# A change to a kernel

A Trainium2 kernel in raw Bass. Each change is traced through the code before it is run; then its result is given, and at the end why.

## The inputs

The reference program's inputs, by name, type and shape:

~~~text
L0_attn_x: float32 [1, 2048, 256]
L0_attn_q_a_w: float32 [682, 256]
L0_attn_q_a_ln: float32 [682]
L0_attn_q_b_w: float32 [2048, 682]
L0_attn_kv_a_w: float32 [96, 256]
L0_attn_kv_a_ln: float32 [32]
L0_attn_kv_b_w: float32 [3072, 32]
L0_attn_o_w: float32 [256, 2048]
L0_ffn_gate_w: float32 [256, 32]
L0_ffn_w_gate: float32 [32, 256, 176]
L0_ffn_w_up: float32 [32, 256, 176]
L0_ffn_w_down: float32 [32, 176, 256]
L0_ffn_sw_gate: float32 [256, 352]
L0_ffn_sw_up: float32 [256, 352]
L0_ffn_sw_down: float32 [352, 256]
L0_c: float32 [1, 256]
L0_wmod: float32 [256, 1536]
~~~

## The kernel

This version passes the check below. Parts that the changes do not touch are left out, as marked.

~~~python
from contextlib import ExitStack
import numpy as np
import concourse.bass as bass
from concourse import mybir
F32 = mybir.dt.float32
F32R = mybir.dt.float32r
I32 = mybir.dt.int32
U32 = mybir.dt.uint32
ALU = mybir.AluOpType
ACT = mybir.ActivationFunctionType
AX = mybir.AxisListType
ds = bass.ds
P = 128
S = 2048
D = 256
T = S // P
DK = D // P
H = 16
ROPE = 64
HALF = ROPE // 2
C = 32
QK = 128
V = 128
KA = ROPE + C
KS = KA + 1
QR = 682
RT = -(-QR // P)
RL = QR - (RT - 1) * P
HC = H * C
QC = 512
E = 32
TOPK = 6
GROUPS = 4
EPG = E // GROUPS
M = 176
MH = M // 2
SH = 2 * M
SLOT_TILES = S * TOPK // P + E
TILES = SLOT_TILES + 2 * T
STEPS_V = 4 * 4 + 2
SCALE = float(1.0 / np.sqrt(np.float32(QK)))
STEPS = 32
CP = 64
class Chain:
    def __init__(self, engine, semaphore):
        self.engine, self.semaphore, self.before, self.now = engine, semaphore, 0, 0
    def __call__(self, instruction):
        instruction.then_inc(self.semaphore, 1)
        self.now += 1
        self.engine.wait_ge(self.semaphore, self.before + self.now)
    def enter(self, i, each):
        self.start, self.each = self.before + self.now, each
        self.before, self.now = self.start + i * each, 0
    def leave(self, end, unit=1):
        assert self.now == self.each * unit, (self.now, self.each, unit)
        self.before, self.now = self.start + end * self.each, 0
def program(nc, a, out):
    top = ExitStack()
    with top:
        def sb(stack, name, cols, dt=F32, parts=P):
            return stack.enter_context(nc.sbuf_tensor(name, [parts, cols], dt))
# ... lines 62 to 67 left out
        slots_dram = nc.dram_tensor("expert_rows", [SLOT_TILES * P + S, D], F32, kind="Internal").ap()
        done_dram = nc.dram_tensor("expert_out", [TILES * P, D], F32, kind="Internal").ap()
# ... lines 70 to 81 left out
def mods_and_weights(nc, a, x, ident, ones, mod, wov, hT, weff, caug, cosq, sinq, k_hi, k_lo, slots_dram, cbar):
    st = ExitStack()
    with st:
        def sb(name, cols, dt=F32):
            return st.enter_context(nc.sbuf_tensor(name, [P, cols], dt))
        def pb(name, banks=1):
            return st.enter_context(nc.psum_tensor(name, [P, 512 * banks], F32))
        def sem(name):
            return st.enter_context(nc.semaphore(name))
# ... lines 91 to 162 left out
        NLW = 9
        @block.sync
        def _(sp):
            sp.sem_inc(a_mm, 2)
            sp.dma_start(x[:, :].rearrange("p (t d) -> p t d", t=T),
                         a["x"].rearrange("(t p) d -> p t d", p=P)).then_inc(ld_x, 16)
            sp.dma_start(ccol[:, 0:DK], a["c"]).then_inc(ld_mod, 16)
            sp.dma_start(wmod.rearrange("p (k n) -> p k n", k=DK),
                         a["wmod"].rearrange("(k p) n -> p k n", p=P)).then_inc(ld_mod, 16)
            sp.dma_start(wqaT[:, :].rearrange("p (k n) -> p k n", k=DK),
                         a["wqaT"].rearrange("(k p) n -> p k n", p=P)).then_inc(ld_w, 16)
            sp.dma_start(wkvT[:, :].rearrange("p (k n) -> p k n", k=DK),
                         a["wkvT"].rearrange("(k p) n -> p k n", p=P)).then_inc(ld_w, 16)
            sp.dma_start(lnkv[:, :], a["lnkv"]).then_inc(ld_w, 16)
            sp.dma_start(cosq[0:ROPE, :], a["cos"]).then_inc(ld_w, 16)
            sp.dma_start(sinq[0:ROPE, :], a["sin"]).then_inc(ld_w, 16)
            sp.dma_start(wqa[:, 0:(RT - 1) * D].rearrange("p (k n) -> p k n", n=D),
                         a["wqa"][0:(RT - 1) * P, :].rearrange("(k p) n -> p k n", p=P)).then_inc(ld_w, 16)
            sp.dma_start(wqa[0:RL, (RT - 1) * D:RT * D], a["wqa"][(RT - 1) * P:QR, :]).then_inc(ld_w, 16)
            sp.dma_start(lnq[:, :], a["lnq"]).then_inc(ld_w, 16)
            sp.dma_start(woT, a["woT"]).then_inc(ld_w, 16)
            sp.dma_start(wv, a["wv"]).then_inc(fold_ready, 16)
            sp.wait_ge(consts, 4)
            sp.dma_start(fold[ROPE:P, :].rearrange("p (h n) -> p h n", h=H)[:, :, ROPE:KA],
                         a["wk"].rearrange("p (h n) -> p h n", h=H)).then_inc(fold_ready, 16)
            with sp.Fori(0, H // 2) as trip_no:
                h = trip_no * 2
                for u in range(2):
                    sp.wait_ge(a_mm, h + u + 1)
                    sp.dma_start(wqb[:, u * QR:(u + 1) * QR],
                                 a["wqb"][:, ds((h + u) * QR, QR)]).then_inc(ld_qb[u], 16)
        @block.gpsimd
        def _(gp):
            step = Chain(gp, pool)
            step(gp.memset(ident[:, :], 0.0))
            step(gp.affine_select(out=ident[:, :], in_=ident[:, :], compare_op=ALU.not_equal, fill=1.0,
                                  base=0, pattern=[[-1, P]], channel_multiplier=1))
            step(gp.memset(ones[:, :], 1.0))
            step(gp.memset(zeros, 0.0))
            step(gp.memset(k_hi[KA:KS, :].bitcast(F32), 1.0))
            step(gp.memset(k_lo[KA:KS, :].bitcast(F32), 0.0))
            step(gp.memset(fold[:, :], 0.0))
            step(gp.memset(caug[:, :], 0.0))
            step(gp.memset(caug[:, :].rearrange("p (t n) -> p t n", t=T)[:, :, C:C + 1], 1.0))
            step(gp.tensor_copy(fold[0:ROPE, :].rearrange("p (h n) -> p h n", h=H)[:, :, 0:ROPE],
                                ident[0:ROPE, 0:ROPE].rearrange("p (h n) -> p h n", h=1).to_broadcast([ROPE, H, ROPE])))
            gp.sem_inc(consts, 4)
            rows = slots_dram.rearrange("(n p r) d -> n p (r d)", p=P, r=2)
            with gp.Fori(0, SLOT_TILES // 2) as n:
                gp.dma_start(rows[ds(n, 1), :, :].rearrange("a p n -> (a p) n"), zeros).then_inc(zeroed, 16)
            gp.wait_ge(zeroed, 16 * (SLOT_TILES // 2))
        @block.scalar
        def _(act):
            act.wait_ge(ld_mod, 32)
            act.activation(ccol[:, DK:2 * DK], ccol[:, 0:DK], ACT.Exp, scale=-1.0).then_inc(exp_c, 1)
            act.wait_ge(var_ready, 1)
            act.activation(rstd[:, :], tmp16[:, 0:T], ACT.Sqrt).then_inc(rstd_ready, 1)
            with act.Fori(0, T // 2) as trip_no:
                t = trip_no * 2
                for u in range(2):
                    act.wait_ge(ht_mm, t + u + 3)
                    act.wait_ge(kv_mm, t + u + 1)
                    act.copy(hTb[:, u * D:(u + 1) * D], pt[u][:, 0:D]).then_inc(ht_ready, 1)
                    act.copy(hT[:, :].rearrange("p (k s) -> p k s", k=DK)[:, :, ds((t + u) * P, P)],
                             pt[u][:, 0:D].rearrange("p (k s) -> p k s", k=DK)).then_inc(ht_ready, 1)
                    act.wait_ge(kv_mm, t + u + 3)
                    for c in range(2):
                        act.activation(pw[u][:, c * 512:c * 512 + 341], pw[u][:, c * 512:c * 512 + 341], ACT.Square,
                                       accum_out=ssq[:, ds((t + u) * 3 + c, 1)])
                    act.wait_ge(kv_ready, t + u + 3)
                    act.activation(junk[:, ds((t + u) * C, C)], ckv[:, ds((t + u) * KA + ROPE, C)], ACT.Square,
                                   accum_out=ssq[:, ds((t + u) * 3 + 2, 1)]).then_inc(squares_ready, 1)
            act.wait_ge(sums_ready, 2)
            act.activation(rq[:, :], tmp16[:, 0:T], ACT.Sqrt).then_inc(roots_ready, 1)
            act.activation(rc[:, :], tmp16[:, T:2 * T], ACT.Sqrt).then_inc(roots_ready, 1)
        @block.vector
        def _(v):
# ... lines 240 to 255 left out
            var = mv[:, :].rearrange("p (t n) -> p t n", n=2)[:, :, 1]
            v.tensor_scalar(tmp16[:, 0:T], var, 1e-5, None, ALU.add).then_inc(var_ready, 1)
            for c in range(3):
                v.wait_ge(mod_mm, c + 1)
# ... lines 260 to 273 left out
            with v.Fori(0, T // 2) as trip_no:
                t = trip_no * 2
                step.enter(t, 2)
                for u in range(2):
# ... lines 278 to 281 left out
                    step(v.tensor_tensor(hb, hb, mod[:, D:2 * D], ALU.mult))
                    v.tensor_tensor(hb, hb, mod[:, 0:D], ALU.add).then_inc(h_ready, 1)
                for u in range(2):
                    v.wait_ge(kv_mm, t + u + 3)
# ... lines 286 to 289 left out
            step(v.tensor_tensor(tmp16[:, 0:T], s3[:, :, 0], s3[:, :, 1], ALU.add))
            v.tensor_scalar(tmp16[:, 0:T], tmp16[:, 0:T], 1.0 / QR, 1e-6, ALU.mult, ALU.add).then_inc(sums_ready, 1)
            v.tensor_scalar(tmp16[:, T:2 * T], s3[:, :, 2], 1.0 / C, 1e-6, ALU.mult, ALU.add).then_inc(sums_ready, 1)
            v.wait_ge(roots_ready, 2)
            step(v.reciprocal(rq[:, :], rq[:, :]))
# ... lines 295 to 440 left out
def attention(nc, hT, weff, caug, cosq, sinq, k_hi, k_lo, ident, cbar):
    st = ExitStack()
    with st:
        def sb(name, cols, dt=F32):
            return st.enter_context(nc.sbuf_tensor(name, [P, cols], dt))
        def pb(name, cols=QC):
            return st.enter_context(nc.psum_tensor(name, [P, cols], F32))
        def sem(name):
            return st.enter_context(nc.semaphore(name))
# ... lines 450 to 475 left out
        vec = sem("vec")
        def beside(first, last):
            at = {s: [] for s in range(STEPS)}
            if not first:
                at[0].append(("copy", 1))
                at[1].append(("turn", 1))
            at[16].append(("copy", 0))
            at[17].append(("turn", 0))
            if not last:
                for c in range(4):
                    at[2 + c].append(("project", c))
                    at[28 + c].append(("row", c))
                for n in range(4 * T):
                    at[6 + (n * 21) // (4 * T)].append(("max", n))
            return at
        ALONE = [("project", c) for c in range(4)] + [("max", n) for n in range(4 * T)] + [("row", c) for c in range(4)]
        def x_use(h, what, last=False):
            kind, c = what
            if h is None:
                return {"project": 0, "row": 4}[kind] + c
            if last:
                return 10 * h + {1: 7, 0: 8}[c]
            return 10 * h + {"turn": {1: 7, 0: 12}.get(c), "project": 8 + c, "row": 13 + c}[kind]
        block = st.enter_context(nc.Block())
        @block.gpsimd
        def _(gp):
            for u in range(2):
                gp.memset(q_lo[u][KA:KS, :].bitcast(F32), 0.0).then_inc(zero_rows, 1)
                gp.wait_ge(zero_rows, u + 1)
            w3 = weff[:, :].rearrange("p (k n) -> p k n", k=DK)
            with gp.Fori(0, H // 2) as trip_no:
                h = trip_no * 2
                for u in range(2):
                    gp.wait_ge(q_ready, 4 * (h + u) + 1)
                    gp.tensor_copy(wq[u][:, :].rearrange("p (k n) -> p k n", k=DK),
                                   w3[:, :, ds((h + u) * KA, KA)]).then_inc(wq_ready, 1)
        @block.scalar
        def _(act):
            with act.Fori(0, H) as h:
                for s in range(STEPS):
                    n = h * STEPS + s
                    act.wait_ge(s_mm, n + 1)
                    act.wait_ge(o_mm, n + 1)
                    act.activation(prob[s % 4][:, :], p_s[s % 2][:, :], ACT.Exp, scale=SCALE).then_inc(p_ready, 1)
        @block.vector
        def _(v):
            step = Chain(v, vec)
            def project(c, g, u, use):
                tok = slice(c * QC, (c + 1) * QC)
                v.wait_ge(x_mm, use + 1)
                v.wait_ge(q_ready, 4 * g + c + 5)
                step(v.tensor_tensor(q_raw[0:KA, :], p_x[0:KA, :], cosq[0:KA, tok], ALU.mult))
                step(v.tensor_tensor(rot[HALF:ROPE, :], p_x[0:HALF, :], sinq[0:HALF, tok], ALU.mult))
                v.tensor_tensor(rot[0:HALF, :], p_x[HALF:ROPE, :], sinq[HALF:ROPE, tok], ALU.mult).then_inc(x_used, 1)
                v.wait_ge(x_used, use + 2)
                step(v.tensor_tensor(q_raw[0:ROPE, :], q_raw[0:ROPE, :], rot[0:ROPE, :], ALU.add))
                step(v.tensor_copy(q_hi[u][0:KA, tok], q_raw[0:KA, :]))
                v.tensor_tensor(q_lo[u][0:KA, tok], q_raw[0:KA, :], q_hi[u][0:KA, tok].bitcast(F32),
                                ALU.subtract).then_inc(q_ready, 1)
            def maximum(n, g):
                v.wait_ge(max_mm, 64 * g + n + 1)
                v.tensor_reduce(maxes[:, n:n + 1], p_m[n % 2][:, :], AX.X, ALU.max).then_inc(max_used, 1)
                if n == 4 * T - 1:
                    v.wait_ge(max_used, 64 * g + n + 3)
                    v.tensor_reduce(maxneg[:, :], maxes[:, :].rearrange("p (t c) -> p t c", c=4), AX.X, ALU.max,
                                    negate=True).then_inc(neg_ready, 1)
                    v.wait_ge(neg_ready, g + 1)
            def row(c, u, use):
                v.wait_ge(x_mm, use + 1)
                v.tensor_copy(q_hi[u][KA:KS, c * QC:(c + 1) * QC], p_x[KA:KS, :]).then_inc(x_used, 1)
            def copy_out(half, h):
                v.wait_ge(o_mm, STEPS * h + 16 * half + 16 + 4)
                v.tensor_copy(att_t[:, :], p_o[:, :]).then_inc(o_copied, 1)
            def turn(half, h, use):
                v.wait_ge(x_mm, use + 1)
                src = p_x[:, :].rearrange("p (b s n) -> p b s n", b=4, s=2)
                r = recip[:, :].rearrange("p (b s n) -> p b s n", b=4, s=2)
                step(v.reciprocal(r, src[:, :, :, C:C + 1]))
                dst = cbar[:, half * 8 * HC:(half + 1) * 8 * HC].rearrange("p (s b n) -> p b s n", s=2, b=4)
                v.tensor_tensor(dst[:, :, :, ds(h * C, C)], src[:, :, :, 0:C], r.to_broadcast([P, 4, 2, C]),
                                ALU.mult).then_inc(x_used, 1)
                v.wait_ge(x_used, use + 2)
            def head(h, u, first=False, last=False):
                for s, todo in beside(first, last).items():
                    for what in todo:
                        kind, c = what
                        if kind == "project":
                            project(c, h + 1, 1 - u, x_use(h, what))
                        elif kind == "max":
                            maximum(c, h + 1)
                        elif kind == "row":
                            row(c, 1 - u, x_use(h, what))
                        elif kind == "copy":
                            copy_out(c, h - c)
                        else:
                            turn(c, h - c, x_use(h, what, last))
# ... lines 572 to 591 left out
        def _(pe):
            for s, n in ((x_used, 1), (q_ready, 5), (max_used, 2), (p_ready, 2), (o_mm, 4), (o_copied, 1)):
                pe.sem_inc(s, n)
            def project(c, g, u, use):
                pe.wait_ge(wq_ready, g + 1)
                pe.wait_ge(x_used, use + 1)
                for k in range(DK):
                    last = pe.matmul(p_x[0:KA, :], wq[u][:, k * KA:(k + 1) * KA],
                                     hT[:, k * S + c * QC:k * S + (c + 1) * QC], start=(k == 0), stop=(k == DK - 1))
                last.then_inc(x_mm, 1)
            def maximum(n, g, u):
                j, kc = n // 4, n % 4
                if kc == 0:
                    pe.wait_ge(q_ready, 4 * g + j // 4 + 6)
                pe.wait_ge(max_used, 64 * g + n + 1)
                pe.matmul(p_m[n % 2][:, :], q_hi[u][0:KA, j * P:(j + 1) * P], k_hi[0:KA, kc * QC:(kc + 1) * QC],
                          start=True, stop=True).then_inc(max_mm, 1)
            def row(c, g, use):
                pe.wait_ge(neg_ready, g + 1)
                pe.wait_ge(x_used, use + 1)
                for j in range(4):
                    last = pe.matmul(p_x[KA:KS, j * P:(j + 1) * P], maxneg[:, 4 * c + j:4 * c + j + 1], ident[:, :],
                                     start=True, stop=True)
                last.then_inc(x_mm, 1)
            def turn(half, h, use):
                pe.wait_ge(o_copied, 2 * h + half + 2)
                pe.wait_ge(x_used, use + 1)
                for b in range(4):
                    last = pe.transpose(p_x[:, b * P:(b + 1) * P], att_t[:, b * P:(b + 1) * P], ident[:, :])
                last.then_inc(x_mm, 1)
            def scores(s, h, u, rows_from):
                half, kt = s // 16, s % 16
                n = STEPS * h + s
                if kt == 0:
                    pe.wait_ge(x_used, rows_from + 2 * half + 3)
                pe.wait_ge(p_ready, n + 1)
                keys = slice(kt * P, (kt + 1) * P)
                for part, (kk, qq) in enumerate(((k_hi, q_hi), (k_hi, q_lo), (k_lo, q_hi))):
                    for j in range(2):
                        c = 2 * half + j
                        last = pe.matmul(p_s[s % 2][:, j * QC:(j + 1) * QC], kk[0:KS, keys],
                                         qq[u][0:KS, c * QC:(c + 1) * QC], start=(part == 0), stop=(part == 2))
                last.then_inc(s_mm, 1)
            def weigh(s, h):
                half, kt = s // 16, s % 16
                n = STEPS * h + s
                pe.wait_ge(p_ready, n + 3)
                if kt == 0:
                    pe.wait_ge(o_copied, 2 * h + half + 1)
                for j in range(2):
                    last = pe.matmul(p_o[j * CP:(j + 1) * CP, :], caug[:, kt * CP:(kt + 1) * CP],
                                     prob[s % 4][:, j * QC:(j + 1) * QC], start=(kt == 0), stop=(kt == 15))
                last.then_inc(o_mm, 1)
            def head(h, u, rows_from, first=False, last=False):
                for s, todo in beside(first, last).items():
                    scores(s, h, u, rows_from)
                    if s:
                        weigh(s - 1, h)
                    elif not first:
                        weigh(STEPS - 1, h - 1)
                    for what in todo:
                        kind, c = what
                        if kind == "project":
                            project(c, h + 1, 1 - u, x_use(h, what))
                        elif kind == "max":
                            maximum(c, h + 1, 1 - u)
                        elif kind == "row":
                            row(c, h + 1, x_use(h, what))
                        elif kind == "turn":
                            turn(c, h - c, x_use(h, what, last))
            pe.wait_ge(zero_rows, 2)
            for kind, c in ALONE:
                if kind == "project":
                    project(c, 0, 0, x_use(None, (kind, c)))
                elif kind == "max":
                    maximum(c, 0, 0)
# ... lines 668 to 677 left out
def ffn(nc, a, x, ident, mod, wov, cbar, slots_dram, done_dram, out):
    outer = ExitStack()
    with outer:
        def keep(name, cols, dt=F32):
            return outer.enter_context(nc.sbuf_tensor(name, [P, cols], dt))
# ... lines 683 to 693 left out
def project_out(nc, x, ident, mod, wov, cbar, mv, rstd):
    st = ExitStack()
    with st:
        def sb(name, cols, dt=F32):
            return st.enter_context(nc.sbuf_tensor(name, [P, cols], dt))
        def sem(name):
            return st.enter_context(nc.semaphore(name))
# ... lines 701 to 705 left out
        p_t = [st.enter_context(nc.psum_tensor(f"p_t{n}", [P, HC], F32)) for n in range(2)]
        p_y = [st.enter_context(nc.psum_tensor(f"p_y{n}", [P, D], F32)) for n in range(2)]
# ... lines 708 to 710 left out
        y_mm = sem("y_mm")
        y_used = sem("y_used")
        vec = sem("vec2")
# ... lines 714 to 718 left out
        def _(gp):
            with gp.Fori(0, T // 2) as trip_no:
                t = trip_no * 2
                for u in range(2):
                    gp.wait_ge(ct_mm, t + u + 1)
                    gp.tensor_copy(cst[u][:, :], cbar[:, ds((t + u) * HC, HC)]).then_inc(c_ready, 1)
        @block.scalar
        def _(act):
            with act.Fori(0, T // 2) as trip_no:
                t = trip_no * 2
                for u in range(2):
                    act.wait_ge(ct_mm, t + u + 3)
                    act.wait_ge(y_mm, t + u + 1)
                    act.copy(ctb[u][:, :], p_t[u][:, :]).then_inc(ct_ready, 1)
            act.wait_ge(var_ready, 1)
            act.activation(rstd[:, :], var[:, :], ACT.Sqrt).then_inc(root_ready, 1)
        @block.vector
        def _(v):
            step = Chain(v, vec)
            with v.Fori(0, T // 2) as trip_no:
                t = trip_no * 2
                step.enter(t, 1)
                for u in range(2):
                    xt = x[:, ds((t + u) * D, D)]
                    v.wait_ge(y_mm, t + u + 3)
                    v.tensor_tensor(gated[:, :], p_y[u][:, :], mod[:, 2 * D:3 * D], ALU.mult).then_inc(y_used, 1)
                    v.wait_ge(y_used, t + u + 3)
                    step(v.tensor_tensor(xt, xt, gated[:, :], ALU.add))
            step.leave(T, 2)
            with v.Fori(0, T) as t:
                v.bn_stats(stats[:, ds(t * 6, 6)], x[:, ds(t * D, D)]).then_inc(stats_ready, 1)
            v.wait_ge(stats_ready, T)
            for t in range(T):
                last = v.bn_aggr(mv[:, t * 2:(t + 1) * 2], stats[:, t * 6:(t + 1) * 6])
            step(last)
            v.tensor_scalar(var[:, :], mv[:, :].rearrange("p (t n) -> p t n", n=2)[:, :, 1], 1e-5, None,
                            ALU.add).then_inc(var_ready, 1)
            v.wait_ge(root_ready, 1)
            step(v.reciprocal(rstd[:, :], rstd[:, :]))
        @block.tensor
        def _(pe):
            for s in (ct_mm, ct_ready, y_mm, y_used):
                pe.sem_inc(s, 2)
            with pe.Fori(0, T // 2) as trip_no:
                t = trip_no * 2
                for u in range(2):
                    pe.wait_ge(c_ready, t + u + 1)
                    pe.wait_ge(ct_ready, t + u + 1)
                    for g in range(4):
                        last = pe.transpose(p_t[u][:, g * P:(g + 1) * P], cst[u][:, g * P:(g + 1) * P], ident[:, :])
                    last.then_inc(ct_mm, 1)
                    pe.wait_ge(ct_ready, t + u + 3)
                    pe.wait_ge(y_used, t + u + 1)
                    for g in range(4):
                        last = pe.matmul(p_y[u][:, :], ctb[u][:, g * P:(g + 1) * P], wov[:, g * D:(g + 1) * D],
                                         start=(g == 0), stop=(g == 3))
                    last.then_inc(y_mm, 1)
def route(nc, a, x, ident, mod, mv, rstd, hall, weight, slot, slot_out, tile_expert, slots_dram):
    st = ExitStack()
    with st:
        def sb(name, cols, dt=F32):
            return st.enter_context(nc.sbuf_tensor(name, [P, cols], dt))
        def sem(name):
            return st.enter_context(nc.semaphore(name))
        PADG = 16
        PADE = E + 8
# ... lines 785 to 806 left out
        before = sb("before", (T + 1) * E)
# ... lines 808 to 815 left out
        p_t = [st.enter_context(nc.psum_tensor(f"p_tn{n}", [P, D], F32)) for n in range(2)]
        p_l = [st.enter_context(nc.psum_tensor(f"p_l{n}", [P, E], F32)) for n in range(2)]
        p_pos = st.enter_context(nc.psum_tensor("p_pos", [P, T * E], F32))
        p_cnt = st.enter_context(nc.psum_tensor("p_cnt", [P, E], F32))
# ... lines 820 to 826 left out
        exped = sem("exped3")
# ... lines 828 to 832 left out
        vec = sem("vec3")
# ... lines 834 to 836 left out
        def _(sp):
            for k in range(DK):
                sp.dma_start(gate[:, k * E:(k + 1) * E], a["gate"][k * P:(k + 1) * P, :]).then_inc(ld, 16)
            sp.dma_start(lower[:, :], a["lower"]).then_inc(ld, 16)
            sp.dma_start(thresholds[:, :], a["thresholds"]).then_inc(ld, 16)
            sp.dma_start(numbers[:, :], a["numbers"]).then_inc(ld, 16)
            sp.wait_ge(kept, T + 2)
            sp.dma_start(slots_dram[SLOT_TILES * P:SLOT_TILES * P + S, :].rearrange("(t p) d -> p t d", p=P),
                         hall[:, :].rearrange("p (t d) -> p t d", t=T)).then_inc(stored, 16)
            sp.wait_ge(stored, 16)
        @block.gpsimd
        def _(gp):
            step = Chain(gp, pool)
            step(gp.memset(ones[:, :], 1.0))
            step(gp.memset(gpad[:, :].rearrange("p (t n) -> p t n", t=T)[:, :, GROUPS:8], -1.0))
            step(gp.memset(gpad[:, :].rearrange("p (t n) -> p t n", t=T)[:, :, 8:PADG], 2.0))
            step(gp.memset(gkey[:, :], 2.0))
            step(gp.memset(ekey[:, :], 2.0))
            step(gp.memset(tsum[:, 0:T], float(E)))
            step(gp.memset(tsum[:, T:2 * T], float(E + 1)))
            step(gp.memset(before[:, 0:E], 0.0))
            gp.memset(epad[:, :].rearrange("p (t n) -> p t n", t=T)[:, :, E:PADE], 2.0).then_inc(pads, 1)
            gp.wait_ge(pads, 1)
            with gp.Fori(0, T // 2) as trip_no:
                t = trip_no * 2
                for u in range(2):
                    gp.wait_ge(h_ready, t + u + 1)
                    gp.tensor_copy(hall[:, ds((t + u) * D, D)], hb[u][:, :]).then_inc(kept, 1)
        @block.scalar
        def _(act):
            with act.Fori(0, T // 2) as trip_no:
                t = trip_no * 2
                for u in range(2):
                    act.wait_ge(t_mm, t + u + 3)
                    act.wait_ge(l_mm, t + u + 1)
                    act.copy(h2T[u][:, :], p_t[u][:, :]).then_inc(t_ready, 1)
                    act.wait_ge(l_mm, t + u + 3)
                    act.activation(sc[:, ds((t + u) * E, E)], p_l[u][:, :], ACT.Exp, scale=-1.0).then_inc(l_used, 1)
        @block.vector
        def _(v):
            step = Chain(v, vec)
            def t3(tensor, n=E):
                return tensor[:, :].rearrange("p (t n) -> p t n", n=n)
            with v.Fori(0, T // 2) as trip_no:
                t = trip_no * 2
                step.enter(t, 2)
                for u in range(2):
# ... lines 884 to 887 left out
                    step(v.tensor_tensor(hb[u][:, :], hb[u][:, :], mod[:, 4 * D:5 * D], ALU.mult))
                    v.tensor_tensor(hb[u][:, :], hb[u][:, :], mod[:, 3 * D:4 * D], ALU.add).then_inc(h_ready, 1)
            step.leave(T, 2)
            v.wait_ge(l_used, T + 2)
# ... lines 892 to 919 left out
            step(last)
            v.tensor_scalar(t3(chosen), t3(erep, PADE)[:, :, 0:E], -5.0, None, ALU.is_equal).then_inc(chosen_ready, 1)
            v.wait_ge(chosen_ready, 1)
            with v.Fori(0, T) as t:
# ... lines 924 to 926 left out
            step.leave(T)
            v.tensor_copy(first[:, :], before[:, T * E:(T + 1) * E]).then_inc(cum_ready, 1)
            step(v.tensor_tensor(wn[:, :], sc[:, :], chosen[:, :], ALU.mult))
            step(v.tensor_reduce(wsum[:, :], t3(wn), AX.X, ALU.add))
# ... lines 931 to 970 left out
        def _(pe):
            for s in (t_mm, t_ready, l_mm, l_used, kept):
                pe.sem_inc(s, 2)
            pe.wait_ge(ld, 16 * (DK + 3))
            with pe.Fori(0, T // 2) as trip_no:
                t = trip_no * 2
                for u in range(2):
                    pe.wait_ge(h_ready, t + u + 1)
                    pe.wait_ge(t_ready, t + u + 1)
                    for k in range(DK):
                        last = pe.transpose(p_t[u][:, k * P:(k + 1) * P], hb[u][:, k * P:(k + 1) * P], ident[:, :])
                    last.then_inc(t_mm, 1)
                    pe.wait_ge(t_ready, t + u + 3)
                    pe.wait_ge(l_used, t + u + 1)
                    for k in range(DK):
                        last = pe.matmul(p_l[u][:, :], h2T[u][:, k * P:(k + 1) * P], gate[:, k * E:(k + 1) * E],
                                         start=(k == 0), stop=(k == DK - 1))
                    last.then_inc(l_mm, 1)
            pe.wait_ge(pads, 1)
            pe.wait_ge(chosen_ready, 1)
            pe.matmul(p_pos[:, :], lower[:, :], chosen[:, :], start=True, stop=False)
            pe.wait_ge(cum_ready, 1)
            pe.matmul(p_pos[:, :], ones[:, :], before[:, 0:T * E], start=False, stop=True).then_inc(pos_mm, 1)
            pe.matmul(p_cnt[:, :], ones[:, :], before[:, T * E:(T + 1) * E], start=True, stop=True).then_inc(pos_mm, 1)
def experts(nc, a, ident, hall, slot, tile_expert, slots_dram, done_dram):
    st = ExitStack()
    with st:
        def sb(name, cols, dt=F32, parts=P):
            return st.enter_context(nc.sbuf_tensor(name, [parts, cols], dt))
        def pb(name):
            return st.enter_context(nc.psum_tensor(name, [P, 512], F32))
        def sem(name):
            return st.enter_context(nc.semaphore(name))
        U = 4
        rows = [sb(f"rows{n}", D) for n in range(U)]
        w_in = [sb(f"w_in{n}", DK * 2 * M) for n in range(U)]
        w_out = [sb(f"w_out{n}", 2 * D, parts=MH) for n in range(U)]
        rT = [sb("rT0", D), sb("rT1", D)]
        ex = [sb("ex0", M), sb("ex1", M)]
        hid = [sb("hid0", M), sb("hid1", M)]
        hidT = [sb("hidT0", 2 * P, parts=MH), sb("hidT1", 2 * P, parts=MH)]
        y = [sb("y0", D), sb("y1", D)]
        stage = [sb("stage0", D), sb("stage1", D)]
        stage_slot = [sb("stage_slot0", 8, U32), sb("stage_slot1", 8, U32)]
        p_r = pb("p_r")
        p_g = [pb(f"p_g{n}") for n in range(U)]
        p_h = pb("p_h")
        p_y = [pb("p_d0"), pb("p_d1")]
        staged = sem("staged")
        issued = sem("issued")
        scattered = [sem("scattered0"), sem("scattered1")]
        row_ld = [sem(f"row_ld{n}") for n in range(U)]
        w_ld = [sem(f"w_ld{n}") for n in range(U)]
        r_mm = sem("r_mm")
        r_used = sem("r_used")
        g_mm = sem("g_mm")
        exped = sem("exped4")
        hid_ready = sem("hid_ready")
        h_mm = sem("h_mm")
        h_used = sem("h_used")
        y_mm = sem("y_mm4")
        y_ready = sem("y_ready")
        y_out = [sem("y_out0"), sem("y_out1")]
        vec = sem("vec4")
        block = st.enter_context(nc.Block())
        CREDIT = {r_mm: U, r_used: 1, g_mm: 2, exped: 0, hid_ready: U, h_mm: 2, h_used: 1, y_mm: U, y_ready: 2}
        w_in_dram = a["w_in"]
        w_out_dram = a["w_out"]
        @block.gpsimd
        def _(gp):
            gp.sem_inc(staged, 1)
            def scatter(t, u):
                gp.tensor_copy(stage[u][:, :], hall[:, ds((t + u) * D, D)])
                gp.tensor_copy(stage_slot[u][:, 0:TOPK], slot[:, ds((t + u) * 8, TOPK)]).then_inc(staged, 1)
                gp.wait_ge(staged, t + u + 2)
                gp.sem_inc(issued, 1)
                for j in range(TOPK):
                    gp.indirect_dma_start(
                        out=slots_dram[0:SLOT_TILES * P, :],
                        out_offset=bass.IndirectOffsetOnAxis(ap=stage_slot[u][:, j:j + 1], axis=0),
                        in_=stage[u][:, :], in_offset=None).then_inc(scattered[u], 16)
            for u in range(2):
                scatter(0, u)
            with gp.Fori(0, T // 2 - 1) as trip_no:
                t = 2 + trip_no * 2
                for u in range(2):
                    gp.wait_ge(scattered[u], 8 * TOPK * t)
                    scatter(t, u)
        @block.sync
        def _(sp):
            for s, n in CREDIT.items():
                if n:
                    sp.sem_inc(s, n)
            def load(i, u, row):
                e = sp.value_load(tile_expert[0:1, ds(i + u, 1)], min_val=0, max_val=E + 1)
                sp.wait_ge(r_mm, i + u + 1)
                sp.dma_start(rows[u][:, :], slots_dram[ds(row, P), :]).then_inc(row_ld[u], 16)
                sp.wait_ge(y_mm, i + u + 1)
                sp.dma_start(w_in[u][:, :].rearrange("p (k n) -> p k n", k=DK),
                             w_in_dram[ds(e, 1), :, :].rearrange("a (k p) n -> p (a k) n", p=P)).then_inc(w_ld[u], 16)
                sp.dma_start(w_out[u][:, :].rearrange("p (k n) -> p k n", k=2),
                             w_out_dram[ds(e, 1), :, :].rearrange("a (k p) n -> p (a k) n", p=MH)).then_inc(w_ld[u], 16)
            with sp.Fori(0, T // U) as trip_no:
                i = trip_no * U
                for u in range(U):
                    load(i, u, (i + u + SLOT_TILES) * P)
            with sp.Fori(0, T // U) as trip_no:
                i = T + trip_no * U
                for u in range(U):
                    load(i, u, (i + u + SLOT_TILES - T) * P)
            for s in scattered:
                sp.wait_ge(s, 16 * TOPK * T // 2)
            with sp.Fori(0, (TILES - 2 * T) // U) as trip_no:
                i = 2 * T + trip_no * U
                for u in range(U):
                    load(i, u, (i + u - 2 * T) * P)
        def tile_of(i, u):
            return i + u
        @block.scalar
        def _(act):
            def copy_rows(n, u):
                act.wait_ge(r_mm, n + U + 1)
                act.wait_ge(g_mm, n + 1)
                act.copy(rT[u % 2][:, :], p_r[:, 0:D]).then_inc(r_used, 1)
            def exp_gate(n, u):
                act.wait_ge(g_mm, n + 3)
                act.wait_ge(hid_ready, n + U - 1)
                act.activation(ex[u % 2][:, :], p_g[u % U][:, 0:M], ACT.Exp, scale=-1.0).then_inc(exped, 1)
            def copy_hidden(n, u):
                act.wait_ge(h_mm, n + 3)
                act.wait_ge(y_mm, n + U - 1)
                act.copy(hidT[u % 2][:, :], p_h[0:MH, 0:2 * P]).then_inc(h_used, 1)
            def store(n, u):
                act.wait_ge(y_ready, n + 3)
                act.dma_start(done_dram[ds(n * P, P), :], y[u % 2][:, :]).then_inc(y_out[u % 2], 16)
            def trip(i, u, ahead=2):
                n = i + u
                copy_hidden(n, u)
                if ahead == 2:
                    copy_rows(n + 2, u + 2)
                    exp_gate(n + 2, u + 2)
                store(n, u)
            for n in range(2):
                copy_rows(n, n)
                exp_gate(n, n)
            with act.Fori(0, (TILES - U) // U) as trip_no:
                i = trip_no * U
                for u in range(U):
                    trip(i, u)
            for u in range(U):
                trip(TILES - U, u, 2 if u < U - 2 else 0)
            for s in y_out:
                act.wait_ge(s, 16 * TILES // 2 + 16)
        @block.vector
        def _(v):
            step = Chain(v, vec)
            def silu(n, u):
                g, up = p_g[u % U][:, 0:M], p_g[u % U][:, M:2 * M]
                v.wait_ge(exped, n + 1)
                v.wait_ge(h_mm, n + 1)
                e = ex[u % 2][:, :]
                step(v.tensor_scalar(e, e, 1.0, None, ALU.add))
                step(v.reciprocal(e, e))
                step(v.tensor_tensor(e, e, g, ALU.mult))
                v.tensor_tensor(hid[u % 2][:, :], e, up, ALU.mult).then_inc(hid_ready, 1)
            def copy_y(n, u):
                v.wait_ge(y_mm, n + U + 1)
                v.wait_ge(y_out[u % 2], 8 * (n - u % 2) + 16)
                v.tensor_copy(y[u % 2][:, :], p_y[u % 2][:, 0:D]).then_inc(y_ready, 1)
            for s in y_out:
                v.sem_inc(s, 16)
            for n in range(2):
                silu(n, n)
            start = step.now
            with v.Fori(0, (TILES - U) // U) as trip_no:
                i = trip_no * U
                step.before, step.now = start + i * 3, 0
                for u in range(U):
                    silu(i + u + 2, u + 2)
                    copy_y(i + u, u)
            step.before, step.now = start + (TILES - U) * 3, 0
            for u in range(U):
                if u < U - 2:
                    silu(TILES - U + u + 2, u + 2)
                copy_y(TILES - U + u, u)
        @block.tensor
        def _(pe):
            def turn_rows(n, u, ring):
                pe.wait_ge(row_ld[u % U], ring)
                pe.wait_ge(r_used, n + 1)
                for k in range(DK):
                    last = pe.transpose(p_r[:, k * P:(k + 1) * P], rows[u % U][:, k * P:(k + 1) * P], ident[:, :])
                last.then_inc(r_mm, 1)
            def gate_up(n, u, ring):
                pe.wait_ge(r_used, n + 2)
                pe.wait_ge(w_ld[u % U], 2 * ring)
                pe.wait_ge(hid_ready, n + 1)
                for k in range(DK):
                    last = pe.matmul(p_g[u % U][:, 0:2 * M], rT[u % 2][:, k * P:(k + 1) * P],
                                     w_in[u % U][:, k * 2 * M:(k + 1) * 2 * M], start=(k == 0), stop=(k == DK - 1))
                last.then_inc(g_mm, 1)
            def turn_hidden(n, u):
                pe.wait_ge(hid_ready, n + U + 1)
                pe.wait_ge(h_used, n + 1)
                for k in range(2):
                    last = pe.transpose(p_h[0:MH, k * P:(k + 1) * P], hid[u % 2][:, k * MH:(k + 1) * MH], ident[:, :])
                last.then_inc(h_mm, 1)
            def down(n, u):
                pe.wait_ge(h_used, n + 2)
                pe.wait_ge(y_ready, n + 1)
                for k in range(2):
                    last = pe.matmul(p_y[u % 2][:, 0:D], hidT[u % 2][:, k * P:(k + 1) * P],
                                     w_out[u % U][:, k * D:(k + 1) * D], start=(k == 0), stop=(k == 1))
                last.then_inc(y_mm, 1)
            def trip(i, u, ring, ahead=2):
                n = i + u
                turn_hidden(n, u)
                if ahead == 2:
                    late = ring + (16 if u + 2 >= U else 0)
                    turn_rows(n + 2, u + 2, late)
                    gate_up(n + 2, u + 2, late)
                down(n, u)
            for n in range(2):
                turn_rows(n, n, 16)
                gate_up(n, n, 16)
            with pe.Fori(0, (TILES - U) // U) as trip_no:
                i = trip_no * U
                for u in range(U):
                    trip(i, u, i * (16 // U) + 16)
            for u in range(U):
                trip(TILES - U, u, 16 * (TILES // U), 2 if u < U - 2 else 0)
def combine(nc, x, mod, weight, slot_out, done_dram, out):
    st = ExitStack()
    with st:
        def sb(name, cols, dt=F32):
            return st.enter_context(nc.sbuf_tensor(name, [P, cols], dt))
        def sem(name):
            return st.enter_context(nc.semaphore(name))
        PARTS = TOPK + 2
# ... lines 1210 to 1219 left out
        vec = sem("vec5")
        block = st.enter_context(nc.Block())
        @block.gpsimd
        def _(gp):
            with gp.Fori(0, T // 2) as trip_no:
                t = trip_no * 2
                for u in range(2):
                    gp.wait_ge(used, t + u + 1)
                    gp.tensor_copy(slot_now[u][:, 0:TOPK], slot_out[:, ds((t + u) * 8, TOPK)]).then_inc(slot_ready, 1)
                    gp.wait_ge(slot_ready, t + u + 1)
                    gp.sem_inc(issued, 1)
                    for j in range(TOPK):
                        gp.indirect_dma_start(
                            out=got[u][:, j * D:(j + 1) * D], out_offset=None,
                            in_=done_dram,
                            in_offset=bass.IndirectOffsetOnAxis(ap=slot_now[u][:, j:j + 1], axis=0)
                        ).then_inc(gathered[u], 16)
        @block.sync
        def _(sp):
            sp.sem_inc(used, 2)
            for s in written:
                sp.sem_inc(s, 16)
            with sp.Fori(0, T // 2) as trip_no:
                t = trip_no * 2
                for u in range(2):
                    sp.wait_ge(used, t + u + 1)
                    for part in range(2):
                        sp.dma_start(got[u][:, (TOPK + part) * D:(TOPK + part + 1) * D],
                                     done_dram[ds((t + u + T * part) * P, P), :]).then_inc(shared[u], 16)
        @block.scalar
        def _(act):
            with act.Fori(0, T // 2) as trip_no:
                t = trip_no * 2
                for u in range(2):
                    act.wait_ge(done, t + u + 1)
                    act.dma_start(out[ds((t + u) * P, P), :], acc[u][:, :]).then_inc(written[u], 16)
            for s in written:
                act.wait_ge(s, 16 * T // 2 + 16)
        @block.vector
        def _(v):
            step = Chain(v, vec)
            with v.Fori(0, T // 2) as trip_no:
                t = trip_no * 2
                step.enter(t, TOPK + 1)
                for u in range(2):
                    g = got[u]
                    v.wait_ge(shared[u], 16 * t + 32)
                    v.wait_ge(gathered[u], 16 * TOPK // 2 * t + 16 * TOPK)
                    v.wait_ge(written[u], 8 * t + 16)
                    step(v.tensor_tensor(acc[u][:, :], g[:, TOPK * D:(TOPK + 1) * D], g[:, (TOPK + 1) * D:PARTS * D],
                                         ALU.add))
                    for j in range(TOPK):
                        ins = v.scalar_tensor_tensor(out=acc[u][:, :], in0=g[:, j * D:(j + 1) * D],
                                                     scalar=weight[:, ds((t + u) * 8 + j, 1)], in1=acc[u][:, :],
                                                     op0=ALU.mult, op1=ALU.add)
                        if j < TOPK - 1:
                            step(ins)
                        else:
                            ins.then_inc(used, 1)
                            v.wait_ge(used, t + u + 3)
                    step(v.tensor_tensor(acc[u][:, :], acc[u][:, :], mod[:, 5 * D:6 * D], ALU.mult))
                    v.tensor_tensor(acc[u][:, :], acc[u][:, :], x[:, ds((t + u) * D, D)], ALU.add).then_inc(done, 1)
            step.leave(T, 2)
def kernel(**inputs):
# ... lines 1284 to 1326 left out
    for name, array in arrays.items():
        array = np.ascontiguousarray(array)
        feed[f"in_{name}"] = array
        aps[name] = nc.dram_tensor(f"in_{name}", array.shape, mybir.dt.from_np(array.dtype), kind="ExternalInput").ap()
    out = nc.dram_tensor("out", [S, D], F32, kind="ExternalOutput").ap()
# ... lines 1332 to 1335 left out
~~~

## The check

Each version is built for the chip and then run in the instruction-level simulator with its race detector on. The run must end, and the outputs must be finite and agree with the reference within bounds. A version can fail by a data race, a semaphore race, a deadlock, NaN or inf, wrong values, a read of memory that it has not written, or a refusal by the build. The simulator fills memory that was never written with NaN and refuses most reads of bytes that still belong to an earlier tile.

## Change 1, to the kernel above

~~~diff
--- before.py
+++ after.py
@@ -486,7 +486,7 @@
                     at[2 + c].append(("project", c))
                     at[28 + c].append(("row", c))
                 for n in range(4 * T):
-                    at[6 + (n * 21) // (4 * T)].append(("max", n))
+                    at[6 + (n * 22) // (4 * T)].append(("max", n))
             return at
         ALONE = [("project", c) for c in range(4)] + [("max", n) for n in range(4 * T)] + [("row", c) for c in range(4)]
         def x_use(h, what, last=False):
@@ -511,6 +511,7 @@
                                    w3[:, :, ds((h + u) * KA, KA)]).then_inc(wq_ready, 1)
         @block.scalar
         def _(act):
+            act.preload_act_table(ACT.Exp)
             with act.Fori(0, H) as h:
                 for s in range(STEPS):
                     n = h * STEPS + s
@@ -619,7 +620,7 @@
                 for b in range(4):
                     last = pe.transpose(p_x[:, b * P:(b + 1) * P], att_t[:, b * P:(b + 1) * P], ident[:, :])
                 last.then_inc(x_mm, 1)
-            def scores(s, h, u, rows_from):
+            def scores(s, h, u, rows_from, between):
                 half, kt = s // 16, s % 16
                 n = STEPS * h + s
                 if kt == 0:
@@ -627,6 +628,8 @@
                 pe.wait_ge(p_ready, n + 1)
                 keys = slice(kt * P, (kt + 1) * P)
                 for part, (kk, qq) in enumerate(((k_hi, q_hi), (k_hi, q_lo), (k_lo, q_hi))):
+                    if part and between:
+                        between.pop(0)()
                     for j in range(2):
                         c = 2 * half + j
                         last = pe.matmul(p_s[s % 2][:, j * QC:(j + 1) * QC], kk[0:KS, keys],
@@ -644,17 +647,18 @@
                 last.then_inc(o_mm, 1)
             def head(h, u, rows_from, first=False, last=False):
                 for s, todo in beside(first, last).items():
-                    scores(s, h, u, rows_from)
+                    maxima = [(lambda c=c: maximum(c, h + 1, 1 - u)) for kind, c in todo if kind == "max"]
+                    scores(s, h, u, rows_from, maxima)
                     if s:
                         weigh(s - 1, h)
                     elif not first:
                         weigh(STEPS - 1, h - 1)
+                    for m in maxima:
+                        m()
                     for what in todo:
                         kind, c = what
                         if kind == "project":
                             project(c, h + 1, 1 - u, x_use(h, what))
-                        elif kind == "max":
-                            maximum(c, h + 1, 1 - u)
                         elif kind == "row":
                             row(c, h + 1, x_use(h, what))
                         elif kind == "turn":
@@ -1024,16 +1028,15 @@
         r_mm = sem("r_mm")
         r_used = sem("r_used")
         g_mm = sem("g_mm")
-        exped = sem("exped4")
+        silued = sem("silued")
         hid_ready = sem("hid_ready")
         h_mm = sem("h_mm")
         h_used = sem("h_used")
         y_mm = sem("y_mm4")
         y_ready = sem("y_ready")
         y_out = [sem("y_out0"), sem("y_out1")]
-        vec = sem("vec4")
         block = st.enter_context(nc.Block())
-        CREDIT = {r_mm: U, r_used: 1, g_mm: 2, exped: 0, hid_ready: U, h_mm: 2, h_used: 1, y_mm: U, y_ready: 2}
+        CREDIT = {r_mm: U, r_used: 1, g_mm: 2, silued: 0, hid_ready: U, h_mm: 2, h_used: 1, y_mm: U, y_ready: 2}
         w_in_dram = a["w_in"]
         w_out_dram = a["w_out"]
         @block.gpsimd
@@ -1070,69 +1073,69 @@
                              w_in_dram[ds(e, 1), :, :].rearrange("a (k p) n -> p (a k) n", p=P)).then_inc(w_ld[u], 16)
                 sp.dma_start(w_out[u][:, :].rearrange("p (k n) -> p k n", k=2),
                              w_out_dram[ds(e, 1), :, :].rearrange("a (k p) n -> p (a k) n", p=MH)).then_inc(w_ld[u], 16)
-            with sp.Fori(0, T // U) as trip_no:
+            def store(n, u):
+                sp.wait_ge(y_ready, n + 3)
+                sp.dma_start(done_dram[ds(n * P, P), :], y[u % 2][:, :]).then_inc(y_out[u % 2], 16)
+            for u in range(U):
+                load(0, u, (u + SLOT_TILES) * P)
+            with sp.Fori(1, T // U) as trip_no:
                 i = trip_no * U
                 for u in range(U):
                     load(i, u, (i + u + SLOT_TILES) * P)
+                    store(i + u - U, u)
             with sp.Fori(0, T // U) as trip_no:
                 i = T + trip_no * U
                 for u in range(U):
                     load(i, u, (i + u + SLOT_TILES - T) * P)
+                    store(i + u - U, u)
             for s in scattered:
                 sp.wait_ge(s, 16 * TOPK * T // 2)
             with sp.Fori(0, (TILES - 2 * T) // U) as trip_no:
                 i = 2 * T + trip_no * U
                 for u in range(U):
                     load(i, u, (i + u - 2 * T) * P)
-        def tile_of(i, u):
-            return i + u
+                    store(i + u - U, u)
+            for u in range(U):
+                store(TILES - U + u, u)
+            for s in y_out:
+                sp.wait_ge(s, 16 * TILES // 2 + 16)
         @block.scalar
         def _(act):
             def copy_rows(n, u):
                 act.wait_ge(r_mm, n + U + 1)
                 act.wait_ge(g_mm, n + 1)
                 act.copy(rT[u % 2][:, :], p_r[:, 0:D]).then_inc(r_used, 1)
-            def exp_gate(n, u):
+            def silu_gate(n, u):
                 act.wait_ge(g_mm, n + 3)
                 act.wait_ge(hid_ready, n + U - 1)
-                act.activation(ex[u % 2][:, :], p_g[u % U][:, 0:M], ACT.Exp, scale=-1.0).then_inc(exped, 1)
+                act.activation(ex[u % 2][:, :], p_g[u % U][:, 0:M], ACT.Silu).then_inc(silued, 1)
             def copy_hidden(n, u):
                 act.wait_ge(h_mm, n + 3)
                 act.wait_ge(y_mm, n + U - 1)
                 act.copy(hidT[u % 2][:, :], p_h[0:MH, 0:2 * P]).then_inc(h_used, 1)
-            def store(n, u):
-                act.wait_ge(y_ready, n + 3)
-                act.dma_start(done_dram[ds(n * P, P), :], y[u % 2][:, :]).then_inc(y_out[u % 2], 16)
             def trip(i, u, ahead=2):
                 n = i + u
                 copy_hidden(n, u)
                 if ahead == 2:
                     copy_rows(n + 2, u + 2)
-                    exp_gate(n + 2, u + 2)
-                store(n, u)
+                    silu_gate(n + 2, u + 2)
+            act.preload_act_table(ACT.Silu)
             for n in range(2):
                 copy_rows(n, n)
-                exp_gate(n, n)
+                silu_gate(n, n)
             with act.Fori(0, (TILES - U) // U) as trip_no:
                 i = trip_no * U
                 for u in range(U):
                     trip(i, u)
             for u in range(U):
                 trip(TILES - U, u, 2 if u < U - 2 else 0)
-            for s in y_out:
-                act.wait_ge(s, 16 * TILES // 2 + 16)
         @block.vector
         def _(v):
-            step = Chain(v, vec)
             def silu(n, u):
-                g, up = p_g[u % U][:, 0:M], p_g[u % U][:, M:2 * M]
-                v.wait_ge(exped, n + 1)
+                up = p_g[u % U][:, M:2 * M]
+                v.wait_ge(silued, n + 1)
                 v.wait_ge(h_mm, n + 1)
-                e = ex[u % 2][:, :]
-                step(v.tensor_scalar(e, e, 1.0, None, ALU.add))
-                step(v.reciprocal(e, e))
-                step(v.tensor_tensor(e, e, g, ALU.mult))
-                v.tensor_tensor(hid[u % 2][:, :], e, up, ALU.mult).then_inc(hid_ready, 1)
+                v.tensor_tensor(hid[u % 2][:, :], ex[u % 2][:, :], up, ALU.mult).then_inc(hid_ready, 1)
             def copy_y(n, u):
                 v.wait_ge(y_mm, n + U + 1)
                 v.wait_ge(y_out[u % 2], 8 * (n - u % 2) + 16)
@@ -1141,14 +1144,11 @@
                 v.sem_inc(s, 16)
             for n in range(2):
                 silu(n, n)
-            start = step.now
             with v.Fori(0, (TILES - U) // U) as trip_no:
                 i = trip_no * U
-                step.before, step.now = start + i * 3, 0
                 for u in range(U):
                     silu(i + u + 2, u + 2)
                     copy_y(i + u, u)
-            step.before, step.now = start + (TILES - U) * 3, 0
             for u in range(U):
                 if u < U - 2:
                     silu(TILES - U + u + 2, u + 2)
~~~

### Trace

1. The hunks in diff order.
 - `beside`: factor 21 becomes 22, which moves the steps of the 64 ("max", n) entries. Touches p_m, maxes, max_mm, max_used.
 - Attention scalar block: `act.preload_act_table(ACT.Exp)` added in front of the loop.
 - `scores`: new parameter `between`; up to two calls are popped between the three parts. Touches p_s[s % 2] and p_m.
 - PE `head`: maxima are collected into a list, given to `scores`, and the rest called after `weigh`, before the loop over `todo`. The "max" branch in that loop goes.
 - Experts semaphores: `exped` becomes `silued`, `vec` goes, CREDIT renamed with 0.
 - Experts sync: `store` moves here from scalar, first load trip peeled, last stores and final y_out waits added.
 - Experts scalar: Exp becomes Silu, `exp_gate` becomes `silu_gate`, store and final waits removed, table preload added.
 - Experts vector: three chained steps removed, one multiply left, Chain bookkeeping removed.

2. Positions of the maxima. The step is 6 + (n*22)//64. For n=0 it is 6. For n=63, 1386//64 = 21, so step 27. Rows start at step 28, and `row` waits `neg_ready`, raised by the vector after n=63 at step 27. No maximum falls past the rows, so the last trip holds.

3. Maxima around the middle. n=29: 638//64 = 9, step 15. n=30 and 31: 660 and 682 give 10, step 16. n=32, 33, 34: 704, 726, 748 give 11, step 17. n=35: 770 gives 12, step 18. Thus step 17 holds three maxima. Its list is filled first by `at[17].append(("turn", 0))`, so the order is turn 0, max 32, max 33, max 34.

4. Credits of max_used. PE gives 2 at the start through `(max_used, 2)`. The vector adds 1 per `tensor_reduce` into `maxes`, 64 per head. PE waits `max_used >= 64 * g + n + 1`. With k maxima of head g reduced, the value is 2 + 64g + k, so maximum n needs k >= n - 1. The vector's own final wait, 64g + 63 + 3 = 64g + 66 = 2 + 64(g+1), agrees with this. PE can therefore be at most two maxima ahead of the vector.

5. Does step 16 still run? The vector's list is copy 0, max 30, max 31. `copy_out(0, h)` waits o_mm >= 32h + 20, which is credit 4 plus weigh(15, h). PE at step 16 runs scores(16) with max 30 (needs k >= 29, meaning 0..28) and max 31 (needs k >= 30, meaning 0..29) popped inside. All of 0..29 belong to steps up to 15 on the vector, which it reaches without the copy. Then weigh(15) follows and releases the copy. Step 16 closes by n=29 lying in step 15.

6. Does step 17 still run? PE order: scores part 0, then `between.pop(0)()` gives max 32, part 1, max 33, part 2, weigh(16), then `for m in maxima: m()` gives max 34, and only then the `todo` loop with turn 0.
 - max 32 needs k >= 31, which is 0..30: met after the vector's step 16.
 - max 33 needs k >= 32, which is 0..31: met at the end of the vector's step 16.
 - weigh(16) has kt == 0 and waits `o_copied >= 2h + 1` with half 1, so 2h + 2: credit 1 plus 2h + 1 copies for the halves so far; the vector's copy 0 of head h gives it at step 16.
 - max 34 needs k >= 33, so max 32 must have been reduced.
 The vector order at step 17 comes from its unchanged `head`, which walks `todo` as listed: `turn(0, ...)` first, and its first line is `v.wait_ge(x_mm, use + 1)`. Max 32 comes after it.

7. Can x_mm reach use + 1 otherwise? For h=0 the turn has use 10*0 + 12. x_mm rises by one for each project, row and turn on PE, in use order. The earlier uses are 0..7 from ALONE and 8..11 from the projects of steps 2 to 5, which makes 12 increments. Use 12 requires 13, and the thirteenth is PE's turn itself. PE stands at max 34 in front of that turn. In numbers for head 0, g = 1: PE waits max_used >= 64 + 35 = 99; the value is 2 + 64 + 32 = 98. The vector waits x_mm >= 13; the value is 12. Neither can move.

8. Is there another increment of max_used or another path on the vector? The printed increments are the credit and the one in `maximum`. The scalar and gpsimd blocks touch neither semaphore. The engines' queues run waits in program order, so nothing behind the wait can pass it. Lines around the loops over heads are left out, but both heads' bodies are printed and the stop lies inside one call. With `first=True` step 17 has the same list, so head 0 already meets it. In the old version PE also ran turn before the maxima, hence both engines took one order.

9. Interleaved maxima and PSUM groups. p_m is a separate tensor from p_s, and the groups on p_s use start on part 0 and stop on part 2. A `start` clears bits over its own 2 KiB bank only, as the Trainium skill's page on PSUM states. Each 512-column fp32 output fills one bank, so the p_s sums survive.

10. Experts, new operands. `silu_gate` waits g_mm >= n + 3 (credit 2, gate_up n done) and hid_ready >= n + U - 1 (credit 4, silu n-2 done), so ex[u % 2] is free. The vector waits silued >= n + 1 before it reads `ex` and `up` from p_g; one PSUM input, one SBUF input. PE rewrites p_g[u] only after hid_ready >= n + 1, which is silu n-4. No bank overlap opens.

11. Experts, stores on sync. First trips: load 0..3, then load 4, store 0, load 5, store 1. `load(4)` waits r_mm >= 5 and y_mm >= 5 (credit 4, down 0). Down 0 needs tiles 0, 1, 2 only, as gate_up(2) precedes it. store(0) waits y_ready >= 3, copy_y 0. At the middle, load(i) needs down(i-4), which needs tile i-2, already loaded. Last, stores 60+ in order through TILES - 1, and y_out waits count 16*TILES/2 + 16 with the vector's credit of 16. The scatter wait between loops stands on gpsimd alone. This ring closes.

12. Scalar table preloads are new calls. The Trainium skill treats a table load as an ordinary step on that engine and lists Silu among the functions; no printed line makes either refused.

13. Weighing. The stop at step 17 of head 0 depends on counts, not on timing, and precedes the experts phase altogether. A refusal of the preload calls is the only earlier candidate and nothing printed supports it. The expected result is a deadlock between PE at maximum 34 and the vector engine at turn 0.

Verdict before the run: it deadlocks (chance of passing: 3 in 100).

### Result

The version deadlocked.

~~~text
DeadlockException: Deadlock detected!
simulate(): machine quiescent with 9 timeline(s) still parked — deadlock:
  Core 0: DVE waits for PE, PE waits for DVE.
  The program has branches, so an instruction said to be still to come may never run.
  Core 0: DVE is stuck at I-1544 (Reciprocal, kernel.py:554): x_mm (Sem139) is 12 and must be >= 13. PE I-2981 (Matmult, kernel.py:621) would add 1, but comes 5 instructions after I-2975, where PE is stuck; 27 more instructions would add to it.
  Core 0: PE is stuck at I-2975 (Matmult, kernel.py:608): max_used (Sem143) is 98 and must be >= 99. DVE I-1549 (TensorReduce, kernel.py:538) would add 1, but comes 3 instructions after I-1544, where DVE is stuck; 159 more instructions would add to it.
  Core 0: SP is stuck at I-5112 (EventSemaphore): barrier_Pool_Activation_PE_DVE_SP_release (Sem97) is 0 and must be >= 1. PL I-5115 (EventSemaphore) would add 4, but comes 10 instructions after I-7403, where PL is stuck; 4 more instructions would add to it.
  Core 0: ACT is stuck at I-1163 (EventSemaphore, just before kernel.py:520): s_mm (Sem145) is 18 and must be >= 19. PE I-2993 (Matmult, kernel.py:635) would add 1, but comes 14 instructions after I-2975, where PE is stuck; 109 more instructions would add to it.
  Core 0: PL is stuck at I-7403 (FusedRegOps, just
~~~

## Trying a fix

Steps 6 and 7 found it: PE is parked at maximum 34 with `max_used` 98 of 99, DVE at turn 0 with `x_mm` 12 of 13. PE must issue the turn before the leftover maximum, matching the vector order; the maxima inside `scores` can stay.

~~~diff
--- before.py
+++ after.py
@@ -654,6 +654,4 @@
                     elif not first:
                         weigh(STEPS - 1, h - 1)
-                    for m in maxima:
-                        m()
                     for what in todo:
                         kind, c = what
@@ -664,4 +662,6 @@
                         elif kind == "turn":
                             turn(c, h - c, x_use(h, what, last))
+                    for m in maxima:
+                        m()
             pe.wait_ge(zero_rows, 2)
             for kind, c in ALONE:
~~~

At step 17 maxima 32 and 33 need only the vector's reductions through step 16. PE then issues turn 0, which lets DVE reduce maximum 32 and release 34. Only step 17 mixes maxima with a turn, so every other order stays. The semaphore totals do not change. The remaining risk is the experts phase, never reached: Silu in the simulator and the stores on the sync engine. Their counts close, so a pass is likely. Chance of passing: 88 in 100.

The patched version passed the check.

The run confirms that PE's turn 0 ahead of maximum 34 breaks the cycle, and that the experts phase behind it ends with values within bounds; the patched version was not run on a chip. The patch cures the fault. It gives up only PE's issue of maximum 34 before turn 0; the maxima inside `scores`, the factor 22 and every other hunk stay. None of those hunks was tested alone.

## Why change 1 failed

Each engine waits in its own program order, so two engines that wait on each other's work need compatible orders; this comes from the code and the message. Before the change both walked one list, turn first, which protected these lines. A chip would hang too (not run): both waits sit in program order on their queues, and the Trainium skill's TensorE page allows only LDWEIGHTS to be pulled ahead.

The trace in hindsight. The forecast was right. Step 7 decided it, with step 6 giving the two orders.

Step 11 is false where it says "Last, stores 60+ in order through TILES - 1": TILES is 96 + 32 + 32 = 160, the loops store up to 155, and the peeled stores are 156 to 159.

Step 12's doubt about refusal is settled, since the build finished and the simulator ran. Step 11's ring and step 10's buffers come after the stop, so the first run does not test them; the patched version ran through both and passed. Step 9 takes `p_m` and `p_s` to be separate tensors, though their declarations are left out.

To carry over. When work is moved earlier inside one engine's step, compare the new order with the order in which the partner engine walks the same list. The two orders may differ as far as the credits reach, so count them for each moved item. Here maxima 32 and 33 may go ahead of turn 0, but maximum 34 needs the reduction of maximum 32, which the vector engine makes only after that turn.
